# Second message layer: building of the source one-hots shared between VectorE and ScalarE, with deeper buffers and new semaphores

A Trainium2 kernel in raw Bass, reviewed for correctness before it was run.

## The reference

~~~python
import numpy as np
import jax
import jax.numpy as jnp
def _softmax(x, axis=-1):
    return jax.nn.softmax(x, axis=axis)
def _gelu(x):
    return jax.nn.gelu(x, approximate=True)
def _silu(x):
    return jax.nn.silu(x)
def _sigmoid(x):
    return jax.nn.sigmoid(x)
def _layernorm(x, axis=-1, eps=1e-05):
    m = jnp.mean(x, axis=axis, keepdims=True)
    v = jnp.var(x, axis=axis, keepdims=True)
    return (x - m) / jnp.sqrt(v + eps)
def _scatter_add(tgt, idx, src, axis=0):
    return tgt.at[idx].add(src)
def _segment_sum(src, seg, n):
    return jax.ops.segment_sum(src, seg, n)
kernel_name = 'mk_gnn_preln_d4_gnn_r8_6945a7'
def setup_inputs(seed: int=0):
    np.random.seed(seed)
    _w = jnp.asarray
    def _rec_inputs():
        import jax
        import jax.numpy as jnp
        _gk = jax.random.key(seed)
        x = -0.0001006 + 1 * jax.random.normal(jax.random.fold_in(_gk, 1), (12500, 48), jnp.float32)
        src = jax.random.randint(jax.random.fold_in(_gk, 2), (400000,), 0, 12500, jnp.int32)
        dst = jax.random.randint(jax.random.fold_in(_gk, 3), (400000,), 0, 12500, jnp.int32)
        _o = jnp.argsort(dst, stable=True)
        src = src[_o]
        dst = dst[_o]
        edge_attr_48 = -4.21973e-05 + 0.999841 * jax.random.normal(jax.random.fold_in(_gk, 12), (400000, 48), jnp.float32)
        edge_weight = jax.random.uniform(jax.random.fold_in(_gk, 14), (400000,), jnp.float32, 0.0, 1)
        return (x, src, dst, edge_attr_48, edge_weight)
    x, src, dst, edge_attr_48, edge_weight = _rec_inputs()
    def _L0_gnn_setup():
        import jax, jax.numpy as jnp
        import numpy as np
        N_NODES = 12500
        N_EDGES = 200000
        D_IN = 48
        D_OUT = 48
        key = jax.random.key(seed)
        k1, k2, k3, k4, k5, k6 = jax.random.split(key, 6)
        inputs = jax.random.normal(k1, (N_NODES, D_IN), dtype=jnp.float32)
        edge_row = jnp.sort(jax.random.randint(k2, (N_EDGES,), 0, N_NODES, dtype=jnp.int64))
        edge_col = jax.random.randint(k3, (N_EDGES,), 0, N_NODES, dtype=jnp.int64)
        edge_val = jax.random.uniform(k4, (N_EDGES,), dtype=jnp.float32)
        std = float(np.sqrt(2.0 / (D_IN + D_OUT)))
        weight = jax.random.normal(k5, (D_IN, D_OUT), dtype=jnp.float32) * std
        bias = jnp.zeros((D_OUT,), dtype=jnp.float32)
        return {'inputs': inputs, 'edge_row': edge_row, 'edge_col': edge_col, 'edge_val': edge_val, 'weight': weight, 'bias': bias}
    _L0_gnn_all = _L0_gnn_setup()
    _L0_gnn_in = {k: v for k, v in _L0_gnn_all.items() if k in ('weight', 'bias')}
    del _L0_gnn_all
    def _L1_gnn_setup():
        import jax, jax.numpy as jnp
        import numpy as np
        N_NODES = 12500
        N_EDGES = 200000
        D_FEAT = 48
        key = jax.random.key(seed)
        k1, k2, k3, k4 = jax.random.split(key, 4)
        node_feat = jax.random.normal(k1, (N_NODES, D_FEAT), dtype=jnp.float32)
        edge_feat = jax.random.normal(k2, (N_EDGES, D_FEAT), dtype=jnp.float32)
        src = jax.random.randint(k3, (N_EDGES,), 0, N_NODES, dtype=jnp.int32)
        dst = jax.random.randint(k4, (N_EDGES,), 0, N_NODES, dtype=jnp.int32)
        eps = jnp.zeros((1,), dtype=jnp.float32)
        return {'node_feat': node_feat, 'edge_feat': edge_feat, 'src': src, 'dst': dst, 'eps': eps}
    _L1_gnn_all = _L1_gnn_setup()
    _L1_gnn_in = {k: v for k, v in _L1_gnn_all.items() if k in ('eps',)}
    del _L1_gnn_all
    def _L2_gnn_setup():
        import jax, jax.numpy as jnp
        import numpy as np
        N_NODES = 12500
        N_EDGES = 200000
        D_FEAT = 48
        N_LAYERS = 2
        key = jax.random.key(seed)
        k1, k2, k3 = jax.random.split(key, 3)
        row = jax.random.randint(k1, (N_EDGES,), 0, N_NODES, dtype=jnp.int32)
        col = jax.random.randint(k2, (N_EDGES,), 0, N_NODES, dtype=jnp.int32)
        x = jax.random.normal(k3, (N_NODES, D_FEAT), dtype=jnp.float32)
        return {'row': row, 'col': col, 'x': x}
    _L2_gnn_all = _L2_gnn_setup()
    _L2_gnn_in = {k: v for k, v in _L2_gnn_all.items() if k in ()}
    del _L2_gnn_all
    def _L3_gnn_setup():
        import jax, jax.numpy as jnp
        import numpy as np
        key = jax.random.key(seed)
        k1, k2 = jax.random.split(key)
        N, C, E = (12500, 48, 200000)
        label_mat = jax.random.uniform(k1, (N, C), dtype=jnp.float32)
        edge_index = jax.random.randint(k2, (2, E), 0, N, dtype=jnp.int64)
        return {'label_mat': label_mat, 'edge_index': edge_index, 'num_nodes': N}
    _L3_gnn_all = _L3_gnn_setup()
    _L3_gnn_in = {k: v for k, v in _L3_gnn_all.items() if k in ()}
    del _L3_gnn_all
    return {'x': x, 'src': src, 'dst': dst, 'edge_attr_48': edge_attr_48, 'edge_weight': edge_weight, 'L0_gnn_weight': _L0_gnn_in['weight'], 'L0_gnn_bias': _L0_gnn_in['bias'], 'L1_gnn_eps': _L1_gnn_in['eps']}
def reference(x, src, dst, edge_attr_48, edge_weight, L0_gnn_weight, L0_gnn_bias, L1_gnn_eps):
    import jax
    import jax.numpy as jnp
    def _L0_gnn_ref(inputs, edge_row, edge_col, edge_val, weight, bias):
        import jax, jax.numpy as jnp
        import numpy as np
        N_NODES = 12500
        N_EDGES = 200000
        D_IN = 48
        D_OUT = 48
        msgs = edge_val[:, None] * inputs[edge_col]
        agg = jax.ops.segment_sum(msgs, edge_row, num_segments=N_NODES)
        return agg @ weight + bias
    def _L1_gnn_ref(node_feat, edge_feat, src, dst, eps):
        import jax, jax.numpy as jnp
        import numpy as np
        N_NODES = 12500
        N_EDGES = 200000
        D_FEAT = 48
        m = jax.nn.relu(node_feat[src] + edge_feat)
        neigh = jax.ops.segment_sum(m, dst, num_segments=N_NODES)
        return (1.0 + eps[0]) * node_feat + neigh
    def _L2_gnn_ref(row, col, x):
        import jax, jax.numpy as jnp
        import numpy as np
        N_NODES = 12500
        N_EDGES = 200000
        D_FEAT = 48
        N_LAYERS = 2
        n = x.shape[0]
        loop = jnp.arange(n, dtype=row.dtype)
        r = jnp.concatenate([row, loop])
        c = jnp.concatenate([col, loop])
        deg = jax.ops.segment_sum(jnp.ones(r.shape, dtype=x.dtype), r, num_segments=n)
        dinv = jnp.where(deg > 0, jax.lax.rsqrt(deg), 0.0)
        w = dinv[r] * dinv[c]
        for _ in range(N_LAYERS):
            x = jax.ops.segment_sum(w[:, None] * x[c], r, num_segments=n)
        return x
    def _L3_gnn_ref(label_mat, edge_index, num_nodes):
        import jax, jax.numpy as jnp
        import numpy as np
        row, col = (edge_index[0], edge_index[1])
        self_loop = jnp.arange(num_nodes, dtype=row.dtype)
        row = jnp.concatenate([row, self_loop])
        col = jnp.concatenate([col, self_loop])
        ones = jnp.ones_like(row, dtype=label_mat.dtype)
        deg = jax.ops.segment_sum(ones, row, num_segments=num_nodes)
        deg_inv_sqrt = jnp.where(deg > 0, jax.lax.rsqrt(deg), 0.0)
        norm = deg_inv_sqrt[row] * deg_inv_sqrt[col]
        msgs = label_mat[row] * norm[:, None]
        out = jax.ops.segment_sum(msgs, col, num_segments=num_nodes)
        return out
    edge_index = jnp.stack([src, dst])
    h = jnp.maximum(_layernorm(x, axis=-1), 0.0)
    x = x + _L0_gnn_ref(h, src, dst, edge_weight, L0_gnn_weight, L0_gnn_bias)
    h = jnp.maximum(_layernorm(x, axis=-1), 0.0)
    x = x + _L1_gnn_ref(h, edge_attr_48, src, dst, L1_gnn_eps)
    h = jnp.maximum(_layernorm(x, axis=-1), 0.0)
    x = x + _L2_gnn_ref(src, dst, h)
    h = jnp.maximum(_layernorm(x, axis=-1), 0.0)
    x = x + _L3_gnn_ref(h, edge_index, 12500)
    return x
_drawn_inputs = setup_inputs
def setup_inputs(seed=0):
    import zlib
    import numpy as np
    out = dict(_drawn_inputs(seed))
    spreads = {'L0_gnn_bias': (0.0, 0.624)}
    factors = {}
    for name, (base, spread) in spreads.items():
        noise = np.random.default_rng([zlib.crc32(name.encode()), seed]).standard_normal(out[name].shape)
        drawn = base * np.exp(spread * noise) if base else spread * noise
        out[name] = jnp.asarray(drawn.astype(out[name].dtype))
    for name, factor in factors.items():
        out[name] = (out[name] * factor).astype(out[name].dtype)
    return out
~~~

## The kernel before

This version passed the check below.

Parts that the change does not touch are left out, as marked.

~~~python
from contextlib import ExitStack
import concourse.bass as bass
from concourse import mybir
F32 = mybir.dt.float32
I32 = mybir.dt.int32
BF16 = mybir.dt.bfloat16
U16 = mybir.dt.uint16
ALU = mybir.AluOpType
ACT = mybir.ActivationFunctionType
AX = mybir.AxisListType.X
N, E, D = 12500, 400000, 48
NB = 98
NP = NB * 128
NT = E // 128
G = 5
L = 5
TL = G * L
MI = NT // TL
NI = MI + 4
NX = NI * TL
RW = 52
BIG = float(2 ** 20)
F8 = mybir.dt.float8e4
SB = 20
CT = 3 * SB
NK = 52 + 1
NC0 = 3200
RB = 99
GB = 10
JG = 10
NPX = NP + 256
PADJ = float(2 ** 22)
OWN = 8192.0
UN = [(0, 9), (9, 9), (18, 9), (27, 9), (36, 9), (45, 8)]
ER = 125
EC = E // ER
SETUP = ["nxi", "x97", "const", "rsf", "rdf", "vio", "cntS", "cntD", "srow", "p0", "M1", "M0", "ready", "seconds"]
NODES = ["var0", "H", "deg"] + [f"w{c}" for c in range(25)] + ["var1", "tab1", "var2", "tab2", "var3",
# ... lines 39 to 65 left out
def build(nc, x, src, dst, ea, ew, weight, bias, eps, out):
    with ExitStack() as ctx:
        def sb(name, shape, dt):
            return ctx.enter_context(nc.sbuf_tensor(name, shape, dt))
        def sem(name):
            return ctx.enter_context(nc.semaphore(name))
        def dram(name, shape, dt):
            return nc.dram_tensor(name, shape, dt, kind="Internal").ap()
# ... lines 74 to 82 left out
        PP = sb("PP", [128, 3 * NX], F32)
# ... lines 84 to 132 left out
        pG = [ctx.enter_context(nc.psum_tensor(f"pG{k}", [128, 512], F32)) for k in range(5)]
        pR = ctx.enter_context(nc.psum_tensor("pR", [128, 512], F32))
        pTf = [ctx.enter_context(nc.psum_tensor(f"pT{k}", [128, 512], F32)) for k in range(2)]
# ... lines 136 to 139 left out
        LAG = [1, 3, 2, 2, 2]
# ... lines 141 to 159 left out
        WHICH = {0: (main, 0), 1: (main, 1), 2: (alt, 0), 3: (alt, 1), 4: (main, 2)}
# ... lines 161 to 205 left out
        def v_oha(v, i, g, oha_s):
            v.tensor_tensor(oha[:, g, 0:G * NB].rearrange("p (t c) -> p t c", c=NB),
                            bc(cols(blkC, i, g), NB), rep(iob[:, 0:NB], G),
                            ALU.is_equal).then_inc(oha_s, 1)
        def v_rank(v, i, g, n, r1, dv):
            v.wait_ge(r1, n + 1)
# ... lines 212 to 222 left out
        NRND = 7
        rounds = [(a, c0, min(4, 25 - c0)) for a in range(3) for c0 in range(0, 25, 4)]
        CH = [(c * 512, min(512, NT - c * 512)) for c in range(NRND)]
# ... lines 226 to 316 left out
        def general_vector(v):
# ... lines 318 to 449 left out
            def messages(i, ranks):
# ... lines 451 to 455 left out
                for g in range(L):
# ... lines 457 to 460 left out
                    v.tensor_tensor(ohb4[:, g, :, :], rep(iob[:, :], G), bc(cols(locT, i, g), 128),
                                    ALU.is_equal).then_inc(b_oh, 1)
                    if ranks:
                        v_rank(v, i, g, n, b_r1, b_dv)
# ... lines 465 to 487 left out
            def sums(k):
                S, p = WHICH[k]
                W = D + 1 if k == 0 else D
# ... lines 491 to 493 left out
                def adds(i, g):
# ... lines 495 to 497 left out
                    for c in range(G):
                        v.wait_ge(S["acc"], n * G + (G * L + p + 1 + c - (k == 0 and c > 0)))
                        a = (hb if k == 0 and c % 2 else ha)[:, bass.ds(js[c] * W, W)]
                        v.tensor_tensor(a, pg(g, W)[:, c * W:(c + 1) * W], a, ALU.add).then_inc(S["acc"], 1)
# ... lines 502 to 506 left out
                def turn(i, second, first=False):
# ... lines 508 to 520 left out
                    for g in range(L):
# ... lines 522 to 536 left out
                        v.tensor_tensor(ohf4[:, g, :, :], rep(iob[:, :], G), bc(cols(loc, i, g), 128),
                                        ALU.is_equal).then_inc(S["oh"], 1)
                        if k == 1:
                            v.wait_ge(s_m, q * 2 + 1)
# ... lines 541 to 603 left out
        def general_tensor(t):
            regs = [t.alloc_register(f"preg{q}") for q in range(G)]
            t.wait_ge(e_v, mv["const"])
            for r, (a, c0, w) in enumerate(rounds):
# ... lines 608 to 614 left out
                for q in range(w):
                    R = (Rsf, Rdf, Rw)[a][:, (c0 + q) * 128:(c0 + q + 1) * 128]
# ... lines 617 to 675 left out
            def sums(k):
                S, p = WHICH[k]
                W = D + 1 if k == 0 else D
# ... lines 679 to 717 left out
        def general_scalar(a):
# ... lines 719 to 732 left out
            with a.If(fl):
                a.wait_ge(c_ta, len(rounds))
                with a.Fori(0, MI) as i:
                    for g in range(L):
# ... lines 737 to 740 left out
                        a.copy(rw4[:, g, :, 50], cols(wC, i, g)).then_inc(f_st, 1)
            def root(name, k, scale, sem_):
                a.wait_ge(e_n, mn[name])
                a.activation(st[:, 3, :], st[:, 2, :], ACT.Sqrt, bias=cst[:, 0:1], scale=scale).then_inc(sem_, 1)
            root("var0", 0, 1.0 / D, n_a)
            a.wait_ge(e_v, mv["ready"])
# ... lines 747 to 777 left out
            def index(k, i, g):
                S, p = WHICH[k]
                a.wait_ge(S["mm"], (i + p * NI) * L + g + 1)
                a.copy(posi[:, g, :], cols(idxN if k in (2, 3) else srcC, i, g)).then_inc(S["ix"], 1)
            for g in range(L):
                index(1, 0, g)
# ... lines 784 to 795 left out
        def general_sync(sp):
# ... lines 797 to 805 left out
            sp.dma_start(wsb[:, :], weight).then_inc(s_ld[4], 16)
            sp.dma_start(bia[:, :], bias.rearrange("(a d) -> a d", a=1).to_broadcast([128, D])).then_inc(s_ld[4], 16)
            sp.dma_start(epc[:, :], eps.rearrange("(a d) -> a d", a=1).to_broadcast([128, 1])).then_inc(s_ld[4], 16)
            sp.wait_ge(s_w, 1)
# ... lines 810 to 861 left out
        cA = dram("cA", (JG, NK, 2, 128, GB * 64), BF16)
        hT = [dram(f"hT{k}", (NPX, 3 * D), BF16) for k in range(3)]
        hS = dram("hS", (NP, 3 * D), BF16)
        part = [dram(f"part{k}", (2 * NPX, D), F32) for k in range(2)]
        fix = Placer(nc, 16512)
        qiof = fix("qiof", [128, 128], F32)
        qidf = fix("qidf", [128, 128], F32)
        qidb = fix("qidb", [128, 128], BF16)
        qonf = fix("qonf", [128, 128], F32)
        qonb = fix("qonb", [128, 128], BF16)
        qlt = fix("qlt", [128, 128], BF16)
        cwin = fix("cwin", [128, 2 * CT], BF16)
        ioc = fix("ioc", [128, 256], BF16)
        msk = fix("msk", [128, 3, SB, 2], BF16)
        qp = fix("qp", [128, 1], F32)
        kc = fix("kc", [128, NK], F32)
        pcs = fix("pcs", [128, 160], F32)
        bs0 = fix("bs0", [1, 160], F32)
        bsi = fix("bsi", [1, 160], I32)
        bsB = fix("bsB", [128, 160], F32)
        gap = fix("gap", [1, NK], F32)
        odd = fix("odd", [1, 64], I32)
        bsp = fix("bsp", [1, 64], I32)
        zt = fix("zt", [128, 7, RB], F32)
        qst = fix("qst", [128, 6, NB], F32)
        qdi = fix("qdi", [128, NB], F32)
        qw = fix("qw", [D, D], F32)
        qbi = fix("qbi", [128, D], F32)
        qep = fix("qep", [128, 1], F32)
        qcs = fix("qcs", [128, 1], F32)
        chk = fix("chk", [128, 8], F32)
# ... lines 893 to 931 left out
        brec = pha("brec", [128, 5, GB, RB], F32)
        smd = pha("smd", [128, 5, GB, 2, 2], BF16)
        smK = pha("smK", [128, JG * GB], BF16)
        soh = pha("soh", [128, 2, GB, 128], BF16)
        doh = pha("doh", [128, 2, GB, 256], BF16)
        rm = pha("rm", [128, 2, GB, D], F32)
        rl = pha("rl", [128, 2, GB, D], BF16)
        stg = pha("stg", [128, 2, 2, GB * 128], F8)
        srT = pha("srT", [128, 128], BF16)
        phb = Placer(nc, fix.off)
        xp = phb("xp", [128, NB, 3, D], BF16)
        scr = phb("scr", [128, NB, D], F32)
        aT = phb("aT", [128, 2, 512], F32)
        erec = phb("erec", [128, 5, GB, RB], F32)
        srow_ = phb("srowB", [128, 5, GB * 128], BF16)
        sT = phb("sT", [128, 2, GB * 128], BF16)
        dm5 = phb("dm5", [128, 5, GB, 2], BF16)
        doh5 = phb("doh5", [128, 5, GB, 256], BF16)
        msum = phb("msum", [128, 2, GB, D], F32)
        mpl = phb("mpl", [128, 2, 3, GB, D], F32)
        nst = phb("nst", [128, 2, D], F32)
        phc = Placer(nc, fix.off)
        nb2 = Placer(nc, phc.off)("nb2", [128, NB, D], F32)
        xpc = phc("xpc", [128, NB, 3, D], BF16)
        xq = Placer(nc, phc.off)("xq", [128, 49, 2, 3 * D], BF16)
        xw = phc("xw", [128, NK, 2, 3 * D], BF16)
        ct = Placer(nc, phc.off)("ct", [128, 7, 5 * 2 * 128], BF16)
        cl = phc("cl", [128, 3, 9, 2, GB * 64], BF16)
        ysC = phc("ysC", [128, 2, GB, D], F32)
        scc = phc("scc", [128, NB, D], F32)
        assert max(x.off for x in (fix, pha, stp, phb, phc)) <= 229312
        B8 = pG + [pR] + pTf
        ioA = B8[2][:, :].bitcast(BF16)[:, 0:256]
        mskA = B8[2][:, :].bitcast(BF16)[:, 256:256 + 6 * SB].rearrange("p (s t two) -> p s t two", s=3, two=2)
        ioB = B8[3][:, :].bitcast(BF16)[:, 0:256]
        def upper(t, rule):
            return t[tuple(slice(None) for _ in t.shape)].bitcast(BF16).rearrange(rule, two=2)
        qh_u = upper(qa, "p (c two) -> p c two")[:, 0:NB * D, 1].rearrange("p (j d) -> p j d", d=D)
        brec_u = upper(brec, "p r b (c two) -> p r b c two")
# ... lines 971 to 980 left out
        NR = 21
# ... lines 982 to 994 left out
        l_dr = [sem(f"l_dr{k}") for k in range(3)]
        l_hw = [sem(f"l_hw{k}") for k in range(3)]
        s_sc = [sem(f"s_sc{k}") for k in range(3)]
        l_b = [sem(f"l_b{k}") for k in range(5)]
        s_pz = [sem(f"s_pz{k}") for k in range(2)]
        s_cs = [sem(f"s_cs{k}") for k in range(2)]
        s_sr = sem("s_sr")
        t_sq = sem("t_sq")
        spare = iter(s_ld + s_cr + s_row + s_rfx + s_g + s_ea + s_efx + alt["g"] + list((
            s_v, s_p, e_v, e_p, s_w, c_tr, c_ta, c_vio, c_cnt, c_cd, c_bp, c_bv, s_ac, n_v, e_n, n_a, n_t, n_s, n_c,
            b_oha, b_r1, b_dv, b_oh, b_tp, b_ev, b_g, b_msg, b_rc, b_pi)))
        def again(n):
            return [next(spare) for _ in range(n)]
        t_tp, t_cp, t_mm = again(3)
        m_sT, m_do, m_ga, m_ad, m_re, m_r1, m_pl, m_sc, m_ev, m_dm = again(10)
        k_e, k_s = again(5), again(5)
        s_nw, s_nr, s_qo = again(3)
        s_ht, l_xw, y_rd, y_ev, y_ad = again(5)
        l_c, l_t = again(3), again(7)
        z_rd, z_ev = again(2)
        z_w = again(2)
        def mcnt(K, s):
            return K * 3 + (s - 2)
        LOADED = {0: [(1, 0), (1, 1), (1, 2)], 1: [(1, 3), (1, 4), (1, 5), (1, 6)], 2: [(1, 7), (1, 8), (1, 9)]}
        SPREAD = {0: [(2, 7), (2, 8), (2, 9)], 1: [(1, 0), (1, 1), (1, 2)], 2: [(1, 3), (1, 4), (1, 5), (1, 6)]}
        SUMMED = {0: [(2, 6), (2, 7), (2, 8)], 1: [(2, 9), (1, 0), (1, 1)], 2: [(1, 2), (1, 3), (1, 4), (1, 5)]}
        def slot_groups(plan, K, s, static):
            return [(K - back, g) for back, g in plan[s] if not (static and K - back < 0)]
        def ncol(K, s):
            return K * CT + s * SB
        TAIL = [(NK - 2, 7), (NK - 2, 8), (NK - 2, 9)] + [(NK - 1, g) for g in range(JG)]
        def nbk(g):
            return NB - g * GB if g == JG - 1 else GB
        def after(K, s, d=1):
            return K + (s + d) // 3, (s + d) % 3
        def landed(K, s):
            return K * 16 + (16 if s == 2 else 0)
        def scattered(K, s):
            return K * (16 * SB) + (80 if s == 2 else 0)
        def slot_free(eng, K, s):
            if isinstance(K, int) and scattered(K - 1, s) <= 0:
                return
            hold(eng, s_sc[s], scattered(K - 1, s))
        def reached(eng, sem_, val):
            if not isinstance(val, int) or val > 0:
                eng.wait_ge(sem_, val)
        def held(eng, sem_, val):
            if not isinstance(val, int) or val > 0:
                hold(eng, sem_, val)
        def chunks(eng, slot):
# ... lines 1045 to 1061 left out
        def _(p):
            def io(ins):
                ins.then_inc(q_io, 1)
            io(p.iota(qiof[:, :], [[1, 128]], base=0, channel_multiplier=0, allow_small_or_imprecise_dtypes=True))
            io(p.iota(qp[:, :], [[0, 1]], base=0, channel_multiplier=1, allow_small_or_imprecise_dtypes=True))
            io(p.iota(ioc[:, :], [[1, 256]], base=0, channel_multiplier=0, allow_small_or_imprecise_dtypes=True))
            io(p.iota(mio[:, :, :, :], [[SB, 3], [1, SB], [0, 2]], base=0, channel_multiplier=0,
                      allow_small_or_imprecise_dtypes=True))
            def scatter(K, s, first=False):
# ... lines 1071 to 1075 left out
                if first or s == 0:
                    for h in range(2):
                        hold(p, s_pz[h], K * 16 + 16)
                for c in range(15 if first else 0, SB):
                    p.indirect_dma_start(recF, bass.IndirectOffsetOnAxis(ap=qpos[:, s, c:c + 1], axis=0),
                                         rec[:, s, c, :], None,
# ... lines 1082 to 1101 left out
        @block.vector
        def _(v):
            ch = Chain(v, q_v, e_q, qxn)
            nch = Chain(v, q_n, e_qn, nnn)
            ch.put(v.memset(qonf[:, :], 1.0))
            ch.put(v.memset(qonb[:, :], 1.0))
            ch.put(v.memset(qcs[:, :], 1e-5))
            ch.put(v.memset(qx3[:, NB - 1, :], 0.0))
            ch.put(v.memset(cmx[:, :], 0.0))
            ch.put(v.memset(vmx[:, :], 0.0))
            ch.put(v.memset(chk[:, :], 1000.0))
            ch.put(v.memset(zz[:, :], 0.0))
            ch(v.memset(cwin[:, :], 0.0))
            ch.put(v.memset(cwin[:, CT - 1:CT], 1.0))
            v.wait_ge(q_io, 2)
            ch(v.tensor_scalar(qidf[:, :], qiof[:, :], qp[:, :], None, ALU.is_equal))
            ch.mark("c0")
            v.wait_ge(q_ld[1], 16)
            ch(v.tensor_copy(tdf[0:ER, 0:EC], tdi[0:ER, 0:EC]))
            ch.mark("cast_d")
            v.wait_ge(q_ld[0], 16)
            ch(v.tensor_copy(tsf[0:ER, 0:EC], tsi[0:ER, 0:EC]))
            ch.mark("cast_s")
            ch(v.memset(zt[:, :, :], 0.0))
            ch.put(v.memset(zt[:, :, 97:99], -1.0))
            ch.put(v.tensor_scalar(qidb[:, :], qiof[:, :], qp[:, :], None, ALU.is_equal))
            ch(v.tensor_scalar(qlt[:, :], qiof[:, :], qp[:, :], None, ALU.is_gt))
            ch.put(v.scalar_tensor_tensor(out=qlt[:, :], in0=qidf[:, :], scalar=OWN, in1=qlt[:, :],
                                          op0=ALU.mult, op1=ALU.add))
            ch.put(v.tensor_scalar(kc[:, :], qiof[:, 0:NK], float(128 * NB), -OWN * NB, ALU.mult, ALU.add))
            v.wait_ge(q_io, 4)
            ch.put(v.tensor_scalar(msk[:, :, :, :], mio[:, :, :, :], qp[:, :], None, ALU.is_gt))
            ch.mark("zt")
            def layernorm(k, sq):
# ... lines 1136 to 1210 left out
            def make_oha(K, s):
                v.tensor_tensor(oha_[:, s, :, :].rearrange("p t (c two) -> p t c two", two=2),
                                blk2[:, bass.ds(ncol(K, s), SB), :].unsqueeze(2).to_broadcast([128, SB, NB // 2, 2]),
                                ioA[:, 0:NB].rearrange("p (c two) -> p c two", two=2).unsqueeze(1)
                                .to_broadcast([128, SB, NB // 2, 2]), ALU.is_equal).then_inc(e_oha, 1)
            def make_hsm(K, s):
                v.wait_ge(e_hs, mcnt(K, s) + 1)
# ... lines 1218 to 1227 left out
            def make_dT(K, s):
                v.wait_ge(l_dr[s], landed(K, s))
                v.tensor_scalar(dT[:, :], drow[:, s, :], pcs[:, bass.ds(K * 3 + s, 1)], None,
                                ALU.is_equal).then_inc(e_dT, 1)
            def highest(K, s, q):
                v.wait_ge(e_rk, mcnt(K, s) * 4 + (q + 1))
# ... lines 1234 to 1340 left out
            with v.Else():
# ... lines 1342 to 1346 left out
                    v.wait_ge(t_mm, c + 1)
                    m = B8[6 + c % 2][:, 0:nj * D].rearrange("p (j d) -> p j d", d=D)
                    nch(v.tensor_tensor(qx3[:, j0:j0 + nj, :], qx3[:, j0:j0 + nj, :], m, ALU.add))
                    nch.mark(f"w{c}")
                v.wait_ge(t_sq, 2)
                nch(v.reciprocal(qdi[:, :], qst[:, 5, :]))
                layernorm(1, scr[:, 0:49, :])
                pieces(xp, scr, scr_u)
                nch.put(v.tensor_copy(B8[3][:, 0:128], ioc[:, :].bitcast(F32)))
                nch.mark("x1")
                nch(v.tensor_scalar(qep[:, :], qep[:, :], 1.0, None, ALU.add))
                nch(v.scalar_tensor_tensor(out=qx3, in0=qh3, scalar=qep[:, :], in1=qx3, op0=ALU.mult, op1=ALU.add))
                def spread(K, g):
                    c = K * JG + g
                    r = g % 5
                    v.wait_ge(k_s[r], K * 32 + (g // 5 * 16 + 16))
                    reached(v, m_ga, c - 1)
                    v.tensor_scalar(sT[:, g % 2, 0:nbk(g) * 128], srow_[:, r, 0:nbk(g) * 128], qp[:, :], None,
                                    ALU.is_equal).then_inc(m_sT, 1)
                    v.wait_ge(m_dm, c + 1)
                    reached(v, m_sc, c - 4)
                    one_hots(doh5[:, r, :, :], dm5[:, r, :, :], GB, 256, ioB).then_inc(m_do, 1)
                def collect(K):
                    v.wait_ge(m_sc, K * JG + JG)
                    reached(v, s_nw, K * 16)
                    v.tensor_reduce(nst[:, :, :], B8[2][:, 0:6 * D].rearrange("p (h k d) -> p h d k", h=2, k=3),
                                    AX.X, ALU.add).then_inc(m_ev, 1)
                def step(K, g, known):
                    c = K * JG + g
                    o, r = g % 2, g % 5
                    if g == 1 and not (known and K == 0):
                        collect(K - 1)
                    if not (known and (K, g) == (NK - 1, JG - 1)):
                        spread(K + (g + 1) // JG, (g + 1) % JG)
                    v.wait_ge(m_ga, c + 1)
                    v.wait_ge(k_e[r], K * 32 + (g // 5 * 16 + 16))
                    reached(v, m_re, c - 1)
                    v.tensor_tensor(msum[:, o, :, :], B8[o][:, 0:GB * D].rearrange("p (b c) -> p b c", c=D),
                                    erec[:, r, :, 0:D], ALU.add).then_inc(m_ad, 1)
# ... lines 1386 to 1397 left out
                def gathered(r, J, o, known):
                    i = J + r * JG
                    v.wait_ge(y_rd, i * 6 + 6)
                    if not (known and i < 2):
                        v.wait_ge(y_ad, i - 1)
                    for b in range(4):
# ... lines 1404 to 1451 left out
        def _(t):
            t.wait_ge(e_q, qm["c0"])
            for r, (a, c0, w) in enumerate(trounds):
# ... lines 1455 to 1463 left out
                for q in range(w):
                    R = (tdf, tsf, tw)[a][0:ER, (c0 + q) * 128:(c0 + q + 1) * 128]
# ... lines 1466 to 1468 left out
            t.wait_ge(q_ev, NR)
            t.matmul(B8[4][:, 0:160], qonf[0:1, :], bs0[0:1, :], start=True, stop=True).then_inc(q_tr, 1)
            t.wait_ge(e_q, qm["locs"])
            for r in range(4):
# ... lines 1473 to 1543 left out
            def slot(K, s, known):
                more = not (known and (K, s) == (NK - 1, 2))
                gs = slot_groups(SUMMED, K, s, known)
                first = len(gs) - (len(SUMMED[s]) - 1)
# ... lines 1548 to 1566 left out
            t.wait_ge(e_q, qm["chk"])
            t.matmul(B8[3][0:1, 0:1], qonf[:, 0:1], chk[:, 7:8], start=True, stop=True).then_inc(q_tr, 1)
            t.wait_ge(e_q, qm["flag"])
            fl2 = t.value_load(flag2[0:1, 0:1], min_val=0, max_val=1)
            with t.If(fl2):
                general_tensor(t)
            with t.Else():
# ... lines 1574 to 1577 left out
                        t.wait_ge(t_cp, c - 1)
                    for q in range(nj):
                        ins = t.transpose(B8[4 + c % 2][0:D, q * 128:(q + 1) * 128], qa3[:, j0 + q, 0:D], qidf[:, :])
                    ins.then_inc(t_tp, 1)
                    t.wait_ge(t_cp, c + 1)
                    if c >= 2:
                        t.wait_ge(e_qn, qn[f"w{c - 2}"])
                    for q in range(nj):
                        ins = t.matmul(B8[6 + c % 2][:, q * D:(q + 1) * D], aT[0:D, c % 2, q * 128:(q + 1) * 128],
                                       qw[:, :], start=True, stop=True)
                    ins.then_inc(t_mm, 1)
                t.wait_ge(e_qn, qn["x1"])
                def pick1(K, g):
                    c = K * JG + g
                    o = g % 2
                    t.wait_ge(m_sT, c + 1)
                    reached(t, m_ad, c - 1)
                    for b in range(nbk(g)):
                        for k in range(3):
                            ins = t.matmul(B8[o][:, b * D:(b + 1) * D], sT[:, o, b * 128:(b + 1) * 128],
                                           xp[:, g * GB + b, k, :], start=(k == 0), stop=(k == 2))
                    ins.then_inc(m_ga, 1)
                def gather1(K, g):
                    c = K * JG + g
                    t.wait_ge(m_pl, c + 1)
                    if g == 0:
                        reached(t, m_ev, K)
                    nb = nbk(g)
                    for b in range(nb):
                        for h in range(2):
                            ins = t.matmul(B8[2][:, h * 3 * D:(h + 1) * 3 * D], doh5[:, g % 5, b, h * 128:(h + 1) * 128],
                                           mpl_u[:, g % 2, :, b, :, 1], start=(g == 0 and b == 0 and h == 0),
                                           stop=(g == JG - 1 and b == nb - 1), skip_group_check=True)
                    ins.then_inc(m_sc, 1)
                def step(K, g, known):
                    if not (known and (K, g) == (NK - 1, JG - 1)):
                        pick1(K + (g + 1) // JG, (g + 1) % JG)
                    if not (known and (K, g) == (0, 0)):
                        gather1(K - 1 if g == 0 else K, (g - 1) % JG)
                pick1(0, 0)
                steps(t, step)
                gather1(NK - 1, JG - 1)
                def dense(r, J, o, known):
                    i = J + r * JG
                    if not (known and i < 2):
                        hold(t, y_ev, i * 4 - 4)
                    for u, (k0, nk) in enumerate(UN):
                        hold(t, l_c[u % 3], i * 32 + (u // 3 * 16 + 16))
                        for k in range(nk):
                            for h in range(2):
                                for b in range(GB):
                                    ins = t.matmul(B8[4 * o + b // 3][:, b % 3 * 3 * D:(b % 3 + 1) * 3 * D],
                                                   clf[:, u % 3, k, h, b * 128:(b + 1) * 128],
                                                   xw[:, k0 + k, h, :],
                                                   start=(k0 + k + h == 0 and b % 3 == 0),
                                                   stop=(k0 + k == NK - 1 and h == 1), skip_group_check=True)
                        ins.then_inc(y_rd, 1)
                for r in range(2):
# ... lines 1636 to 1641 left out
                def handing(i, o, nw, known):
                    if not (known and i < 2):
                        hold(t, z_ev, i * 4 - 4)
                    for q in range(49):
# ... lines 1646 to 1661 left out
        def _(a):
            for r, (m, c0, w) in enumerate(trounds):
                a.wait_ge(q_tr, r + 1)
                o = (dstF, srcF, wN)[m][:, CT:CT + NT].rearrange("p (t c) -> p c t", c=25)[:, c0:c0 + w, :]
                a.copy(o, B8[r % 4][:, 0:w * ER].rearrange("p (c t) -> p c t", t=ER)).then_inc(q_ev, 1)
            def root(name, src_, dst_, scale, bias):
                a.wait_ge(e_qn, qn[name])
                if bias:
                    a.activation(qst[:, dst_, :], qst[:, src_, :], ACT.Sqrt, bias=qcs[:, 0:1],
                                 scale=scale).then_inc(t_sq, 1)
                else:
                    a.activation(qst[:, dst_, :], qst[:, src_, :], ACT.Sqrt).then_inc(t_sq, 1)
# ... lines 1674 to 1705 left out
            def bucket(K, g, known):
# ... lines 1707 to 1724 left out
                a.dma_start(cA[g, bass.ds(K, 1)].rearrange("k h p c -> p (k h) c"), stgB[:, o, :, :]).then_inc(s_cs[o], 16)
                if g % 5 == 0 and not (known and K + 3 > NK):
                    hold(a, s_pz[g // 5], K * 16 + 48)
                    prefill(K + 3, g // 5)
                if g == JG - 1:
                    hold(a, e_tp, K + 1)
                    held(a, s_sr, K * 16)
                    a.copy(srT[0:NB, :], pTb[0:NB, 0:128]).then_inc(e_tc, 1)
                    hold(a, e_tc, K + 1)
# ... lines 1734 to 1736 left out
            def slot(K, s, known):
                more = not (known and (K, s) == (NK - 1, 2))
                meta(K, s)
                gs = slot_groups(SUMMED, K, s, known)
                first = len(gs) - (len(SUMMED[s]) - 1)
                if known and (K, s) == (1, 1):
                    places(0, 0)
                for b, g in gs[:max(first, 0)]:
# ... lines 1745 to 1757 left out
            with a.Else():
                root("agg", 5, 5, 1.0, False)
                for c in range(25):
                    nj = min(4, NB - c * 4)
                    a.wait_ge(t_tp, c + 1)
                    if c >= 2:
                        a.wait_ge(t_mm, c - 1)
                    a.copy(aT[0:D, c % 2, 0:nj * 128], B8[4 + c % 2][0:D, 0:nj * 128]).then_inc(t_cp, 1)
                root("var1", 2, 3, 1.0 / D, True)
                a.wait_ge(e_qn, qn["x1"])
                def codes(K, g):
                    c = K * JG + g
                    r = g % 5
                    a.wait_ge(k_e[r], K * 32 + (g // 5 * 16 + 16))
                    reached(a, m_do, c - 4)
                    a.copy(dm5[:, r, :, :], erec[:, r, :, 98:99].to_broadcast([128, GB, 2])).then_inc(m_dm, 1)
                def step(K, g, known):
                    c = K * JG + g
                    o = g % 2
                    if not (known and K == NK - 1 and g >= JG - 2):
                        codes(K + (g + 2) // JG, (g + 2) % JG)
                    a.wait_ge(m_ad, c + 1)
                    reached(a, m_sc, c - 1)
                    a.activation(mpl[:, o, 0, :, :], msum[:, o, :, :], ACT.Relu).then_inc(m_re, 1)
                codes(0, 0)
                codes(0, 1)
                steps(a, step)
                root("var2", 2, 3, 1.0 / D, True)
                root("var3", 2, 3, 1.0 / D, True)
        @block.sync
        def _(sp):
            reg = sp.alloc_register("base")
            sp.dma_start(tdi[0:ER, 0:EC], dst.rearrange("(p c) -> p c", p=ER)).then_inc(q_ld[1], 16)
            sp.dma_start(tsi[0:ER, 0:EC], src.rearrange("(p c) -> p c", p=ER)).then_inc(q_ld[0], 16)
            sp.dma_start(tw[0:ER, 0:EC], ew.rearrange("(p c) -> p c", p=ER)).then_inc(q_ld[2], 16)
            sp.wait_ge(e_q, qm["c0"])
            sp.dma_start(qx3[:, 0:NB - 1, :], x[0:(NB - 1) * 128, :].rearrange("(j p) d -> p j d", p=128)).then_inc(q_ld[3], 16)
            sp.dma_start(qx3[0:N - (NB - 1) * 128, NB - 1, :], x[(NB - 1) * 128:N, :]).then_inc(q_ld[3], 16)
            sp.dma_start(qw[:, :], weight).then_inc(q_ld[3], 16)
            sp.dma_start(qbi[:, :], bias.rearrange("(a d) -> a d", a=1).to_broadcast([128, D])).then_inc(q_ld[3], 16)
            sp.dma_start(qep[:, :], eps.rearrange("(a d) -> a d", a=1).to_broadcast([128, 1])).then_inc(q_ld[3], 16)
            for k in range(2):
# ... lines 1800 to 1810 left out
            def base(tab, at, top):
                sp.load(reg, tab[0:1, bass.ds(at, 1)])
                return sp.snap(reg, min_val=0, max_val=top)
            def load_drow(K, s):
                sp.dma_start(drow[:, s, :], dlD.rearrange("t p -> (t p)")[bass.ds(ncol(K, s) * 128, SB * 128)]
# ... lines 1816 to 1819 left out
            def load_ea(K, s):
                slot_free(sp, K, s)
                if isinstance(K, int) and K == 0:
                    sp.dma_start(rec[:, s, 15:SB, 0:D], rowsE[:, NT - 5:NT, :]).then_inc(l_ea[s], 16)
                else:
                    sp.dma_start(rec[:, s, :, 0:D], rowsE[:, bass.ds((K - 1) * CT + s * SB, SB), :]).then_inc(l_ea[s], 16)
            def load_bucket(K, g):
                c = K * JG + g
                if g == 0:
                    for s in range(3):
                        held(sp, s_sc[s], scattered(K, s))
                held(sp, e_ag, c - 4)
                nb = nbk(g)
                sp.dma_start(brec[:, g % 5, 0:nb, :], recB[bass.ds(K, 1), :, g * GB:g * GB + nb, :]
                             .rearrange("k s j c -> (k s) j c")).then_inc(l_b[g % 5], 16)
# ... lines 1835 to 1840 left out
            def slot(K, s, known):
                n = mcnt(K, s)
                last = 3 * K + s if known else 0
                if last + 2 < 3 * NK:
                    held(sp, e_dT, n)
                    load_drow(*after(K, s, 2))
                    held(sp, e_ga, n * 2)
                    load_hw(*after(K, s, 2))
                if last + 1 < 3 * NK:
                    load_ea(*after(K, s))
                for b, g in slot_groups(LOADED, K, s, known):
                    load_bucket(b, g)
            chunks(sp, slot)
            for g in range(JG):
                load_bucket(NK - 1, g)
            sp.wait_ge(e_q, qm["flag"])
            fl2 = sp.value_load(flag2[0:1, 0:1], min_val=0, max_val=1)
            with sp.If(fl2):
                general_sync(sp)
            with sp.Else():
                sp.wait_ge(e_qn, qn["x1"])
                def load_group(K, g):
                    c = K * JG + g
                    r = g % 5
                    nb = nbk(g)
                    held(sp, m_ad, c - 4)
                    held(sp, m_dm, c - 4)
                    sp.dma_start(erec[:, r, 0:nb, :], recB[bass.ds(K, 1), :, g * GB:g * GB + nb, :]
                                 .rearrange("k s j c -> (k s) j c")).then_inc(k_e[r], 16)
                    held(sp, m_sT, c - 4)
                    sp.dma_start(srow_[:, r, 0:nb * 128], srD.rearrange("k j s -> k (j s)")
                                 [bass.ds(K, 1), g * GB * 128:(g * GB + nb) * 128].to_broadcast([128, nb * 128])
                                 ).then_inc(k_s[r], 16)
                def store_chunk(K):
                    hold(sp, m_ev, K + 1)
                    r = base(bsp, K, NPX + NP)
                    sp.dma_start(part[0][bass.ds(r, 256), :].rearrange("(h p) c -> p h c", p=128),
                                 nst[:, :, :]).then_inc(s_nw, 16)
                def step(K, g, known):
                    load_group(K, g)
                    if g == 6 and not (known and K == 0):
                        store_chunk(K - 1)
                steps(sp, step)
                store_chunk(NK - 1)
                sp.wait_ge(s_nw, NK * 16)
                sp.wait_ge(e_qn, qn["free"])
                for k, o in enumerate((qh3, scr[:, :, :])):
                    sp.dma_start(o, part[0][k * NPX:k * NPX + NP, :].rearrange("(j p) c -> p j c", p=128)).then_inc(s_nr, 16)
                for r in range(2):
                    sp.wait_ge(e_qn, qn[("t1", "t2")[r]])
                    sp.dma_start(hT[1 + r][0:NP, :].rearrange("(j p) c -> p j c", p=128),
                                 xpc[:, :, :, :].rearrange("p j k d -> p j (k d)")).then_inc(s_ht, 16)
                    sp.wait_ge(s_ht, r * 16 + 16)
                    for K in range(NK):
                        b = base(bsi, K * 3, NP)
                        sp.dma_start(xw[:, K, :, :], hT[1 + r][bass.ds(b, 256), :].rearrange("(h p) c -> p h c", p=128)
                                     ).then_inc(l_xw, 16)
                    def load_cA(J, known):
                        i = J + r * JG
                        for u, (k0, nk) in enumerate(UN):
                            if not (known and i == 0 and u < 3):
                                hold(sp, y_rd, i * 6 + (u - 2))
                            sp.dma_start(cl[:, u % 3, 0:nk, :, :].rearrange("p k h c -> p (k h) c"),
# ... lines 1904 to 1913 left out
                def load_turned(i, nk, known):
                    for q in range(49):
                        if not (known and q < 7 and i == 0):
                            hold(sp, z_rd, i * 49 + (q - 6))
                        sp.dma_start_transpose(
# ... lines 1919 to 1921 left out
                def store_windows(i, o, nk, known):
                    hold(sp, z_ev, i * 4 + (4 if nk == 5 else 2))
                    for k in range(nk):
                        b = base(bsp, i * 5 + k, NPX + NP)
# ... lines 1926 to 1946 left out
_INS = ["x", "src", "dst", "edge_attr_48", "edge_weight", "L0_gnn_weight", "L0_gnn_bias", "L1_gnn_eps"]
def kernel(**inputs):
# ... lines 1949 to 1954 left out
    for name in _INS:
        a = _np.ascontiguousarray(inputs[name])
        arrays[f"in_{name}_dram"] = a
        args.append(nc.dram_tensor(f"in_{name}_dram", a.shape, _mybir.dt.from_np(a.dtype), kind="ExternalInput").ap())
    args.append(nc.dram_tensor("out_0_dram", (N, D), F32, kind="ExternalOutput").ap())
# ... lines 1960 to 1963 left out
~~~

## The change

The source one-hot `sT` for each group of ten blocks was built entirely by VectorE with an `is_equal`. The change leaves even groups there and moves odd groups to ScalarE, which forms `relu(1 - |s - p|)` in two activations through a scratch tile `far`. `sT` grows from two slots to five so that either engine can run ahead of TensorE. Separate counters `m_sT` and `m_sU` tell TensorE and the loader which half is ready, and ScalarE prepares its odd groups two to three steps early.

~~~diff
--- before.py
+++ after.py
@@ -873,8 +873,9 @@
         cwin = fix("cwin", [128, 2 * CT], BF16)
         ioc = fix("ioc", [128, 256], BF16)
         msk = fix("msk", [128, 3, SB, 2], BF16)
         qp = fix("qp", [128, 1], F32)
+        nqp = fix("nqp", [128, 1], F32)
         kc = fix("kc", [128, NK], F32)
         pcs = fix("pcs", [128, 160], F32)
         bs0 = fix("bs0", [1, 160], F32)
         bsi = fix("bsi", [1, 160], I32)
@@ -943,9 +944,10 @@
         scr = phb("scr", [128, NB, D], F32)
         aT = phb("aT", [128, 2, 512], F32)
         erec = phb("erec", [128, 5, GB, RB], F32)
         srow_ = phb("srowB", [128, 5, GB * 128], BF16)
-        sT = phb("sT", [128, 2, GB * 128], BF16)
+        sT = phb("sT", [128, 5, GB * 128], BF16)
+        far = phb("far", [128, GB * 128], BF16)
         dm5 = phb("dm5", [128, 5, GB, 2], BF16)
         doh5 = phb("doh5", [128, 5, GB, 256], BF16)
         msum = phb("msum", [128, 2, GB, D], F32)
         mpl = phb("mpl", [128, 2, 3, GB, D], F32)
@@ -1006,14 +1008,17 @@
         def again(n):
             return [next(spare) for _ in range(n)]
         t_tp, t_cp, t_mm = again(3)
         m_sT, m_do, m_ga, m_ad, m_re, m_r1, m_pl, m_sc, m_ev, m_dm = again(10)
+        m_fr, m_sU = again(2)
         k_e, k_s = again(5), again(5)
         s_nw, s_nr, s_qo = again(3)
         s_ht, l_xw, y_rd, y_ev, y_ad = again(5)
         l_c, l_t = again(3), again(7)
         z_rd, z_ev = again(2)
         z_w = again(2)
+        def rowed(K, g):
+            return (m_sU, K * 5 + (g + 1) // 2) if g % 2 else (m_sT, K * 5 + g // 2 + 1)
         def mcnt(K, s):
             return K * 3 + (s - 2)
         LOADED = {0: [(1, 0), (1, 1), (1, 2)], 1: [(1, 3), (1, 4), (1, 5), (1, 6)], 2: [(1, 7), (1, 8), (1, 9)]}
         SPREAD = {0: [(2, 7), (2, 8), (2, 9)], 1: [(1, 0), (1, 1), (1, 2)], 2: [(1, 3), (1, 4), (1, 5), (1, 6)]}
@@ -1113,8 +1118,9 @@
             ch.put(v.memset(zz[:, :], 0.0))
             ch(v.memset(cwin[:, :], 0.0))
             ch.put(v.memset(cwin[:, CT - 1:CT], 1.0))
             v.wait_ge(q_io, 2)
+            ch.put(v.tensor_scalar(nqp[:, :], qp[:, :], -1.0, None, ALU.mult))
             ch(v.tensor_scalar(qidf[:, :], qiof[:, :], qp[:, :], None, ALU.is_equal))
             ch.mark("c0")
             v.wait_ge(q_ld[1], 16)
             ch(v.tensor_copy(tdf[0:ER, 0:EC], tdi[0:ER, 0:EC]))
@@ -1358,12 +1364,13 @@
                 nch(v.scalar_tensor_tensor(out=qx3, in0=qh3, scalar=qep[:, :], in1=qx3, op0=ALU.mult, op1=ALU.add))
                 def spread(K, g):
                     c = K * JG + g
                     r = g % 5
-                    v.wait_ge(k_s[r], K * 32 + (g // 5 * 16 + 16))
-                    reached(v, m_ga, c - 1)
-                    v.tensor_scalar(sT[:, g % 2, 0:nbk(g) * 128], srow_[:, r, 0:nbk(g) * 128], qp[:, :], None,
-                                    ALU.is_equal).then_inc(m_sT, 1)
+                    if g % 2 == 0:
+                        v.wait_ge(k_s[r], K * 32 + (g // 5 * 16 + 16))
+                        reached(v, m_ga, c - 4)
+                        v.tensor_scalar(sT[:, r, 0:nbk(g) * 128], srow_[:, r, 0:nbk(g) * 128], qp[:, :], None,
+                                        ALU.is_equal).then_inc(m_sT, 1)
                     v.wait_ge(m_dm, c + 1)
                     reached(v, m_sc, c - 4)
                     one_hots(doh5[:, r, :, :], dm5[:, r, :, :], GB, 256, ioB).then_inc(m_do, 1)
                 def collect(K):
@@ -1589,13 +1596,13 @@
                 t.wait_ge(e_qn, qn["x1"])
                 def pick1(K, g):
                     c = K * JG + g
                     o = g % 2
-                    t.wait_ge(m_sT, c + 1)
+                    t.wait_ge(*rowed(K, g))
                     reached(t, m_ad, c - 1)
                     for b in range(nbk(g)):
                         for k in range(3):
-                            ins = t.matmul(B8[o][:, b * D:(b + 1) * D], sT[:, o, b * 128:(b + 1) * 128],
+                            ins = t.matmul(B8[o][:, b * D:(b + 1) * D], sT[:, g % 5, b * 128:(b + 1) * 128],
                                            xp[:, g * GB + b, k, :], start=(k == 0), stop=(k == 2))
                     ins.then_inc(m_ga, 1)
                 def gather1(K, g):
                     c = K * JG + g
@@ -1770,18 +1777,34 @@
                     r = g % 5
                     a.wait_ge(k_e[r], K * 32 + (g // 5 * 16 + 16))
                     reached(a, m_do, c - 4)
                     a.copy(dm5[:, r, :, :], erec[:, r, :, 98:99].to_broadcast([128, GB, 2])).then_inc(m_dm, 1)
+                def distances(K, g):
+                    r = g % 5
+                    a.wait_ge(k_s[r], K * 32 + (g // 5 * 16 + 16))
+                    a.activation(far[:, 0:nbk(g) * 128], srow_[:, r, 0:nbk(g) * 128], ACT.Abs,
+                                 bias=nqp[:, 0:1]).then_inc(m_fr, 1)
+                def none_away(K, g):
+                    c = K * JG + g
+                    a.wait_ge(m_fr, K * 5 + (g + 1) // 2)
+                    reached(a, m_ga, c - 4)
+                    a.activation(sT[:, g % 5, 0:nbk(g) * 128], far[:, 0:nbk(g) * 128], ACT.Relu, bias=qonf[:, 0:1],
+                                 scale=-1.0).then_inc(m_sU, 1)
                 def step(K, g, known):
                     c = K * JG + g
                     o = g % 2
                     if not (known and K == NK - 1 and g >= JG - 2):
                         codes(K + (g + 2) // JG, (g + 2) % JG)
                     a.wait_ge(m_ad, c + 1)
                     reached(a, m_sc, c - 1)
                     a.activation(mpl[:, o, 0, :, :], msum[:, o, :, :], ACT.Relu).then_inc(m_re, 1)
+                    n = g + (2 if o else 3)
+                    if not (known and K == NK - 1 and n >= JG):
+                        (none_away if o else distances)(K + n // JG, n % JG)
                 codes(0, 0)
                 codes(0, 1)
+                distances(0, 1)
+                none_away(0, 1)
                 steps(a, step)
                 root("var2", 2, 3, 1.0 / D, True)
                 root("var3", 2, 3, 1.0 / D, True)
         @block.sync
@@ -1858,17 +1881,18 @@
             with sp.If(fl2):
                 general_sync(sp)
             with sp.Else():
                 sp.wait_ge(e_qn, qn["x1"])
-                def load_group(K, g):
+                def load_group(K, g, known):
                     c = K * JG + g
                     r = g % 5
                     nb = nbk(g)
                     held(sp, m_ad, c - 4)
                     held(sp, m_dm, c - 4)
                     sp.dma_start(erec[:, r, 0:nb, :], recB[bass.ds(K, 1), :, g * GB:g * GB + nb, :]
                                  .rearrange("k s j c -> (k s) j c")).then_inc(k_e[r], 16)
-                    held(sp, m_sT, c - 4)
+                    if not (known and c < 5):
+                        hold(sp, *((m_sT, K * 5 + (g - 3) // 2) if g % 2 else (m_sU, K * 5 + (g - 4) // 2)))
                     sp.dma_start(srow_[:, r, 0:nb * 128], srD.rearrange("k j s -> k (j s)")
                                  [bass.ds(K, 1), g * GB * 128:(g * GB + nb) * 128].to_broadcast([128, nb * 128])
                                  ).then_inc(k_s[r], 16)
                 def store_chunk(K):
@@ -1876,9 +1900,9 @@
                     r = base(bsp, K, NPX + NP)
                     sp.dma_start(part[0][bass.ds(r, 256), :].rearrange("(h p) c -> p h c", p=128),
                                  nst[:, :, :]).then_inc(s_nw, 16)
                 def step(K, g, known):
-                    load_group(K, g)
+                    load_group(K, g, known)
                     if g == 6 and not (known and K == 0):
                         store_chunk(K - 1)
                 steps(sp, step)
                 store_chunk(NK - 1)
~~~

## The check

The check is the build for the chip, then a run in the instruction-level simulator with its race detector on. The run must end, and the outputs must be finite and agree with the reference within bounds. The ways it can end:

A. it passes
B. a data race: two accesses to the same memory (SBUF, PSUM or DRAM) that nothing orders, a PSUM bank conflict among them
C. a semaphore race: a wait that different increments can meet, or an increment or clear that is not ordered with a wait and can change what the wait sees
D. deadlock or hang: instructions wait on each other for ever, whether the build finds the cycle, the simulator stops, or the run times out
E. NaN or inf turns up in an output or on the way
F. wrong values: finite, but they differ from the reference by more than the check allows
G. a read of memory that was never written or still holds another tile's data, or an access out of bounds
H. the build refuses the kernel: no space, an operand or instruction that the hardware rules do not allow, or a check of the builder such as low-precision accumulation
I. the chip stops the program with an error

## The review, before the run

Notation: c = 10K + g is the running group number.

**Counts TensorE waits on.** `rowed` gives `(m_sU, K*5 + (g+1)//2)` for odd g, which is 1..5 within a chunk. For even g it gives `(m_sT, K*5 + g//2 + 1)`, also 1..5. VectorE increments `m_sT` only under `if g % 2 == 0`. ScalarE increments `m_sU` once per odd group. Both counts are exact, and each semaphore has one producer.

**ScalarE schedule.** The prologue does `distances(0, 1)` and `none_away(0, 1)`. An even step runs `distances(c+3)` and an odd step runs `none_away(c+2)`. Groups 3, 5, 7, 9 are therefore paired at steps (0,1), (2,3), (4,5), (6,7), and group 1 of the next chunk at (8,9). In the last chunk only n = 11 is dropped. Every odd group is built once, and the wait `m_fr >= K*5 + (g+1)//2` matches.

**sT slots.** Slot c%5 was last used by c-5. Both writers wait `m_ga` at c-4, so pick1 of c-5 has finished. TensorE waited for that group's writer first, so the write-after-write between the two engines is ordered too.

**srow slots.** Group c overwrites the row of c-5, which has the opposite parity.
- For odd g, the loader waits `m_sT >= 5K + (g-3)/2`, which is exactly the even groups up to c-5. For example, (0,5) gives 1 and (K,1) gives 5K-1.
- For even g, it waits `m_sU >= 5K + (g-4)/2`: (0,6) gives 1 and (K,0) gives 5K-2, meaning (K-1,5).
- `m_sU` follows `m_fr`, so the Abs read has ended.
- The first five loads skip the wait.
- `k_s[r]` reaches K*32+16 or K*32+32 as before. The next load of a slot cannot start until its reader has waited on the full count.

**far.** Read after write on ScalarE is covered by the `m_fr` wait. The next `distances` overwrites `far` after `none_away` has read it, on the same in-order engine with no semaphore. ScalarE's queue is strict FIFO (the Trainium skill, "TensorE: Matmul & The Clock Gate"), so the later write follows the earlier read. Two successive writes of `far` are separated by the `m_fr` wait. This is the place that deserves the least trust.

**Deadlock.** `distances(c+3)` needs load c+3, which needs `m_ad` and `m_dm` at c-1 and `m_sT` for c-2. ScalarE at step c has already seen `m_ad >= c+1`, so all of these have happened. `none_away(c+2)` needs `m_ga >= c-2`, already implied. Pick1(c+1) for odd c+1 needs ScalarE step c-1, which needs the add of c-1 and gather c-3. Of TensorE's work, both depend only on what was issued earlier. At the chunk edge, `store_chunk(K-1)` gates load (K,7) on `m_ev >= K`. VectorE gives that at step (K,1), and ScalarE asks for (K,7) only at step (K,4). No cycle was found.

**Numerics.** Row codes are compared exactly with 0..127 by the VectorE path, so valid codes are integers. Empty slots appear to carry the -1 from `zt`, for which |−1−p| >= 1 gives zero. A match gives exactly 1, and a large code is still at least 1 away after bf16 rounding. `nqp` is put before a chained wait and is reached through `x1`. `qonf` holds 1.0.

**Initialisation.** `far`, `sT` and `srow_` are all cut to `nbk(g)*128`, so group 9 uses 1024 columns throughout.

**Space.** The phb list grows by 7680 + 2560 bytes to about 140.6 KB. The phc list from the same origin is about 150.5 KB, so phb does not set a new maximum. `nqp` adds only a few bytes to `fix`. The semaphore pool has 29 named spares plus eight lists, against 47 now needed. The list lengths are not all shown but look ample.

**Aliasing.** The enlarged phb could reach pha tiles that it missed before. ScalarE starts only after `x1`, well past the earlier phase. Release to phc goes through TensorE and the final collect.

**PSUM.** There are no new PSUM accesses.

Chances: A 82%, B 6%, C 1%, D 3%, E 1%, F 2%, G 1%, H 4%, I 0%.

Forecast: A

## The result

The version failed with a data race.

~~~text
RaceCondition: Single-core race (core 0)
WRITE(far_125) without proper synchronization with prior op READ(far_125) which is Activation instruction #4983, but this WRITE is only synchronized with Activation instructions through #4982.
Prior Instruction I-34500 : ACT Activation wait:S[s_row2]>=1 out=[dt.bfloat16@sT_124_set+1280:[[6400, 128], [1, 1280]]] in=[dt.bfloat16@far_125_set:[[1280, 128], [1, 1280]], dt.float32@qonf_53_set:[[128, 128], [1, 1]], -1, 0] func=ActivationFunctionType.Relu  update:S[s_row3]++1
Current Instruction I-34506 : ACT Activation wait:S[s_g2]>=16 out=[dt.bfloat16@far_125_set:[[1280, 128], [1, 1280]]] in=[dt.bfloat16@srowB_123_set+3840:[[6400, 128], [1, 1280]], dt.float32@nqp_60_set:[[1, 128], [1, 1]], 1, 0] func=ActivationFunctionType.Abs  update:S[s_row2]++1
~~~

## The repair

A later version passed the same check. Against the failing version:

~~~diff
--- before.py
+++ after.py
@@ -1775,18 +1775,19 @@
                 def codes(K, g):
                     c = K * JG + g
                     r = g % 5
                     a.wait_ge(k_e[r], K * 32 + (g // 5 * 16 + 16))
                     reached(a, m_do, c - 4)
                     a.copy(dm5[:, r, :, :], erec[:, r, :, 98:99].to_broadcast([128, GB, 2])).then_inc(m_dm, 1)
                 def distances(K, g):
                     r = g % 5
                     a.wait_ge(k_s[r], K * 32 + (g // 5 * 16 + 16))
+                    reached(a, m_sU, K * 5 + g // 2)
                     a.activation(far[:, 0:nbk(g) * 128], srow_[:, r, 0:nbk(g) * 128], ACT.Abs,
                                  bias=nqp[:, 0:1]).then_inc(m_fr, 1)
                 def none_away(K, g):
                     c = K * JG + g
                     a.wait_ge(m_fr, K * 5 + (g + 1) // 2)
                     reached(a, m_ga, c - 4)
                     a.activation(sT[:, g % 5, 0:nbk(g) * 128], far[:, 0:nbk(g) * 128], ACT.Relu, bias=qonf[:, 0:1],
                                  scale=-1.0).then_inc(m_sU, 1)
                 def step(K, g, known):
~~~

## Why

The fault is in `far`, a single scratch tile with no slot index. `distances` writes it with an Abs and `none_away` reads it with a Relu, both on ScalarE. `none_away` waits for the Abs with `a.wait_ge(m_fr, K * 5 + (g + 1) // 2)`, so the read after the write is ordered. Nothing orders the next Abs after the Relu's read. `distances` waits only on `k_s[r]`, which says that the row has been loaded.

The operands in the message identify the two trips.

- **The Relu** waits `S[s_row2]>=1` and writes `sT` at +1280, which is slot 1. Only K = 0, g = 1 gives `K * 5 + (g + 1) // 2` = 1, so this is `none_away(0, 1)` from the prologue. `s_row2` is `m_fr` and `s_row3` is `m_sU`.
- **The Abs** reads `srowB` at +3840, which is slot 3, and waits for 16. `K * 32 + (g // 5 * 16 + 16)` is 16 only for K = 0, g < 5. So this is `distances(0, 3)`, called at the end of step (0,0) with n = 0 + 3.

Between the two calls ScalarE runs `codes(0, 2)`, `a.wait_ge(m_ad, c + 1)` with value 1, and the Relu into `mpl`. None of these shows that the first Relu has completed.

- `m_ad >= 1` follows VectorE's add for group 0, which follows `m_ga >= 1`, which is `pick1(0, 0)`.
- `pick1(0, 0)` waits on `m_sT`.
- The first waiter on `m_sU` is `pick1(0, 1)`, and its increment takes `m_ga` to 2, which ScalarE has not asked for.

The write is therefore ordered through the instruction before the Relu and not through the Relu itself, which is what "only synchronized with Activation instructions through #4982" says. If #4982 is the Abs of group 1, it is known complete through the Relu's own `m_fr` wait. The message does not name #4982.

The gap is in every trip, not only the first. At an even step c, `distances(c+3)` overwrites what `none_away(c+1)` read. The waits `m_ad >= c+1` and `m_sc >= c-1` reach TensorE's work only up to `pick1(c)`. `pick1(c+1)`, which waits for that Relu, is one group later.

The repair is one line: `reached(a, m_sU, K * 5 + g // 2)` in `distances`. For odd g, `g // 2` counts the earlier odd groups of the chunk, and 5K counts those of earlier chunks.

- For (0,1) the value is 0 and no wait is emitted.
- For (0,3) it is 1, which is the completion of `none_away(0, 1)`.
- For (1,1) it is 5, which is the completion of `none_away(0, 9)`.

The Abs then starts only after the previous reader of `far` has completed, so the line adds the missing order and does not merely quiet the checker. It cannot deadlock, because each awaited `none_away` stands earlier in ScalarE's own program and that program already had to pass its waits.

The repair contains no other line, and the repaired version passed. The semaphore counts, the five slots of `sT`, the loader's waits, the space and the numerics therefore held under the same check. No run with a second `far` slot is shown.

## On a chip

Nothing shown settles whether a chip would go wrong. The Trainium skill, "ScalarE: Activation LUTs", says back-to-back ACTIVATEs overlap, so issue order alone is not completion. In the code, however, a copy, a wait on `m_ad` and another Relu stand between the read and the overwrite on a FIFO queue, so harm looks unlikely and the checker objects to an order that is not stated.

## The review in hindsight

The review found the exact pair and called it "the place that deserves the least trust", but had already closed it with: "on the same in-order engine with no semaphore", and concluded "so the later write follows the earlier read". It took FIFO issue for completion and gave B 6%.

The change itself argued against that step. `none_away` waits on `m_fr`, a semaphore that only ScalarE increments, to see ScalarE's own previous write. The code thus treats program order on one engine as insufficient. The review accepted that wait for the read after the write but did not ask for its counterpart in the other direction.

Once the question is put, the code answers it. `m_sU` is the only increment attached to the read of `far`. Its waiters in the change are `rowed` in `pick1` and the loader, and neither leads back to ScalarE in time: `m_ad >= c+1` reaches `pick1(c)`, while `none_away(c+1)` is first awaited by `pick1(c+1)`. The review followed the same chain when checking for deadlock but did not use it to check `far`.

The rest of its counts agree with the repaired run, which changed none of them.

## What to carry to other kernels

When work moves to another engine through a single-slot scratch tile, list both orders for it: the reader after the writer, and the next writer after the reader. The race detector asked for the second here even though both instructions sit on one in-order engine. For each overwrite, name the semaphore that the last reader, or a later compute instruction of its engine, increments and check that the writer waits for that count, directly or through a chain, or that an explicit drain orders the two. Work the chain out with group numbers, because here it fell one group short on every trip.
